# A change to a kernel

A Trainium2 kernel in raw Bass. Each change is traced through the code before it is run; then its result is given, and at the end why.

## The inputs

The reference program's inputs, by name, type and shape:

~~~text
L0_attn_x: float32 [4, 1024, 128]
L0_attn_Wqkv_w: float32 [384, 128]
L0_attn_Wqkv_b: float32 [384]
L0_attn_gn_w: float32 [128]
L0_attn_gn_b: float32 [128]
L0_attn_out_w: float32 [128, 128]
L0_attn_out_b: float32 [128]
L0_ffn_router_w: float32 [16, 128]
L0_ffn_bias: float32 [16]
L0_ffn_gate_w: float32 [16, 128, 128]
L0_ffn_up_w: float32 [16, 128, 128]
L0_ffn_down_w: float32 [16, 128, 128]
L0_ffn_sh_gate_w: float32 [128, 256]
L0_ffn_sh_up_w: float32 [128, 256]
L0_ffn_sh_down_w: float32 [256, 128]
~~~

## The kernel

This version passes the check below. Parts that the changes do not touch are left out, as marked.

~~~python
from contextlib import ExitStack
import concourse.bass as bass
from concourse import mybir
F32 = mybir.dt.float32
F32R = mybir.dt.float32r
ALU = mybir.AluOpType
ACT = mybir.ActivationFunctionType
AX = mybir.AxisListType
P = 128
HEAD = 4
EPS = 1e-5
GROUPS, PER_GROUP = 4, 4
# ... lines 13 to 16 left out
TILES = BLOCK // P
NEAR_ZERO = 2.0 ** -24
TAKEN = -2.0 ** 126
FIRSTS = (3.0e38, 2.5e38, 2.0e38, 1.5e38)
def macaron_kernel(nc, x, Wqkv_w, Wqkv_b, gn_w, gn_b, out_w, out_b, router_w, bias,
                   gate_w, up_w, down_w, sh_gate_w, sh_up_w, sh_down_w, out):
    BATCH, SEQ, D = x.shape
    E = router_w.shape[0]
    UNITS = SHARED + E
    PAIR = 2 * UNITS
    BT = SEQ // P
# ... lines 28 to 31 left out
    ATT0, ATT1 = 2, BATCH + 2
# ... lines 33 to 43 left out
    SQUARE = 32
    ATT_OPS = 18
    ATT_ACT = 9
    ATT_PE = 8
    GROUP_OPS = 6
    assert D == P and BT * P == SEQ and NBLK == 2 * BATCH and E == GROUPS * PER_GROUP
    x_v = x.rearrange("b (p j) d -> b p j d", j=BT)
    out_v = out.rearrange("b (p h j) d -> b h p j d", h=2, j=TILES)
    ctx = ExitStack()
    with ctx:
        def sb(name, shape, dt=F32):
            return ctx.enter_context(nc.sbuf_tensor(name, shape, dt))
        def pb(name):
            return ctx.enter_context(nc.psum_tensor(name, [P, 512], F32))
        def sem(name):
            return ctx.enter_context(nc.semaphore(name))
        X = sb("X", [P, BATCH * BT, P])
        W_in = sb("W_in", [P, UNITS, 3, P])
        W_hi = sb("W_hi", [P, UNITS, 3, P], F32R)
        W_lo = sb("W_lo", [P, UNITS, 3, P], F32R)
        XT = sb("XT", [P, BLOCK])
        XT_hi = sb("XT_hi", [P, 2, BLOCK], F32R)
        XT_lo = sb("XT_lo", [P, 2, BLOCK], F32R)
        S = sb("S", [P, 2, BLOCK])
# ... lines 68 to 72 left out
        YT = sb("YT", [P, BLOCK])
# ... lines 74 to 83 left out
        XN = sb("XN", [P, TILES, P])
# ... lines 85 to 100 left out
        ones = sb("ones", [P, P])
        ident = sb("ident", [P, P])
        warm = sb("warm", [P, 1])
        half = sb("half", [P, BT])
        before = sb("before", [P, TILES, GROUPS, GROUPS])
        blk1 = sb("blk1", [P, P])
        R_in = sb("R_in", [E, P])
        RT = sb("RT", [P, E])
# ... lines 109 to 114 left out
        WkT = sb("WkT", [P, P])
        WvT = sb("WvT", [P, P])
        WoT = sb("WoT", [P, P])
        bk = sb("bk", [P, 1])
        bvb = sb("bvb", [P, P])
        bob = sb("bob", [P, P])
        gw = sb("gw", [P, 1])
        gb = sb("gb", [P, 1])
        ast = sb("ast", [P, BT, 6])
        adiff = sb("adiff", [P, BT])
        asq = sb("asq", [P, BT])
        anmean = sb("anmean", [P, BT])
# ... lines 127 to 136 stand in the diff
        Gn = sb("Gn", [P, P])
        Gc = sb("Gc", [P, P + 1])
        Mf = sb("Mf", [P, P])
        Mm = sb("Mm", [P, P])
        AT = sb("AT", [P, P + 1])
        Am = sb("Am", [P, P])
        columns = sb("columns", [P, 2, SQUARE])
        across = sb("across", [P, SQUARE])
        head_sums = sb("head_sums", [P, SQUARE // HEAD])
        dev = sb("dev", [P, 1])
        gvar = sb("gvar", [P, 1])
        dmean = sb("dmean", [P, 1])
        grstd = sb("grstd", [P, 1])
        gsc1 = sb("gsc1", [P, 1])
        zb = sb("zb", [P, P])
        ATs = sb("ATs", [P, P])
# ... lines 153 to 158 stand in the diff
        gateP = [pb("gateP0"), pb("gateP1")]
        upP = [pb("upP0"), pb("upP1")]
        yP = pb("yP")
        prepP = pb("prepP")
        backP = pb("backP")
        attP = pb("attP")
        combT = nc.dram_tensor("combT", [STEPS, E, BLOCK], F32, kind="Internal").ap()
        x_rows = nc.dram_tensor("x_rows", [STEPS, BLOCK, P], F32, kind="Internal").ap()
        y_rows = nc.dram_tensor("y_rows", [STEPS, BLOCK, P], F32, kind="Internal").ap()
        xa_rows = nc.dram_tensor("xa_rows", [BATCH, SEQ, P], F32, kind="Internal").ap()
        x_first, x_rest = sem("x_first"), sem("x_rest")
        w_in = [sem(f"w_in{i}") for i in range(1 + E // ESEM)]
        router_in, small_in = sem("router_in"), sem("small_in")
        ebias_in, x_second, x_third = sem("ebias_in"), sem("x_second"), sem("x_third")
        const_seq = sem("const_seq")
        w_hi_done, w_lo_done = sem("w_hi_done"), sem("w_lo_done")
        setup_psum, setup_sb = sem("setup_psum"), sem("setup_sb")
        gate_done, up_done, down_done = sem("gate_done"), sem("up_done"), sem("down_done")
        silu_done, mul_done = sem("silu_done"), sem("mul_done")
        gate_weighted = sem("gate_weighted")
        high_done, low_done = sem("high_done"), sem("low_done")
        y_copied, y_turned, x_updated = sem("y_copied"), sem("y_turned"), sem("x_updated")
        y_stored, y_in, rows_stored, rows_in = sem("y_stored"), sem("y_in"), sem("rows_stored"), sem("rows_in")
        stats_seq, rstd_ready, xn_ready = sem("stats_seq"), sem("rstd_ready"), sem("xn_ready")
        xt_done, xt_hi_ready, xt_lo_ready = sem("xt_done"), sem("xt_hi_ready"), sem("xt_lo_ready")
        xt_ready = sem("xt_ready")
        logits_done, silu_route, route_seq = sem("logits_done"), sem("silu_route"), sem("route_seq")
        router_split, logits_turned, logits_summed = sem("router_split"), sem("logits_turned"), sem("logits_summed")
        norm_seq = sem("norm_seq")
        row_added = sem("row_added")
        ct_done, ct_ready, ct_stored = sem("ct_done"), sem("ct_ready"), sem("ct_stored")
        spread_done = sem("spread_done")
        cb_in = [sem(f"cb_in{i}") for i in range(E // CSEM)]
        stored = sem("stored")
        up_half, mul_half, high_half, low_half = sem("up_half"), sem("mul_half"), sem("high_half"), sem("low_half")
        y_half, y_back_half, x_half = sem("y_half"), sem("y_back_half"), sem("x_half")
        att_seq = sem("att_seq")
# ... lines 196 to 202 stand in the diff
        first_turned, first_copied, first_high = sem("first_turned"), sem("first_copied"), sem("first_high")
        down_in, down_hi_done, down_lo_done = sem("down_in"), sem("down_hi_done"), sem("down_lo_done")
        spread_square = sem("spread_square")
        block = ctx.enter_context(nc.Block())
        first_up = (upP[0], upP[1], attP, yP, upP[0], upP[1])
        first_weights = (backP, prepP, backP, attP)
        HALVES = (slice(0, BLOCK // 2), slice(BLOCK // 2, BLOCK))
        def unit_at(step, w):
# ... lines 211 to 221 left out
        def _(sp):
            sp.dma_start(X[:, 0:TILES, :], x_v[0][:, 0:TILES, :]).then_inc(x_first, 16)
            sp.dma_start(R_in[:, :], router_w).then_inc(router_in, 16)
            sp.dma_start(ebias[:, :], bias.unsqueeze(0).broadcast_to([P, E])).then_inc(ebias_in, 16)
            sp.dma_start(X[:, TILES:BT, :], x_v[0][:, TILES:BT, :]).then_inc(x_second, 16)
            for i, w in enumerate((sh_gate_w, sh_up_w)):
                sp.dma_start(W_in[:, 0:SHARED, i, :],
                             w.rearrange("d (s f) -> d s f", s=SHARED)).then_inc(w_in[0], 16)
            for g in range(E // ESEM):
                if g == 1:
                    sp.dma_start(W_in[:, 0:SHARED, 2, :],
                                 sh_down_w.rearrange("(s f) d -> f s d", s=SHARED)).then_inc(down_in, 16)
                for i, w in enumerate((gate_w, up_w, down_w)):
                    sp.dma_start(W_in[:, SHARED + g * ESEM:SHARED + (g + 1) * ESEM, i, :],
                                 w[g * ESEM:(g + 1) * ESEM].rearrange("e k m -> k e m")
                                 ).then_inc(w_in[1 + g], 16)
            sp.dma_start(X[:, BT:2 * BT, :], x_v[1]).then_inc(x_third, 16)
            small = ((Wq[:, 0:P], Wqkv_w[0:P]),
# ... lines 240 to 246 left out
                        (bvb[:, :], Wqkv_b[2 * P:3 * P].unsqueeze(0).broadcast_to([P, P])),
                        (bob[:, :], out_b.unsqueeze(0).broadcast_to([P, P])))
            def spread_weights(t):
                sp.wait_ge(ct_ready, t + 1)
                if t < 2:
                    sp.dma_start(combT[t].rearrange("e (j p) -> (e j) p", p=P),
                                 CT).then_inc(ct_stored, 16)
                else:
                    squares = combT[t].rearrange("e (j a c) -> a (e j) c", j=TILES, c=SQUARE)
                    for a in range(P // SQUARE):
                        sp.dma_start(squares[a].rearrange("(m r) c -> r m c", r=SQUARE),
                                     CTB[a * SQUARE:(a + 1) * SQUARE, :].rearrange("r (m c) -> r m c", c=SQUARE)
                                     ).then_inc(ct_stored, 16)
            def load_weights(t):
                sp.wait_ge(ct_stored, weights_stored(t))
                for g in range(SPREAD // CSEM if t == 0 else 0, E // CSEM):
                    if t > 0:
                        sp.wait_ge(gate_weighted, E * (t - 1) + (g + 1) * CSEM)
                    src = combT[t:t + 1, g * CSEM:(g + 1) * CSEM, :]
                    sp.dma_start(CB[:, g * CSEM:(g + 1) * CSEM, :],
                                 src.broadcast_to([P, CSEM, BLOCK])).then_inc(cb_in[g], 16)
            def turn_output(t):
                sp.wait_ge(y_turned, t + 1)
                squares = y_rows[t].rearrange("(m c) (b r) -> b c m r", c=SQUARE, r=SQUARE)
                for b in range(P // SQUARE):
                    sp.dma_start(squares[b], YB[b * SQUARE:(b + 1) * SQUARE, :]
                                 .rearrange("c (m r) -> c m r", r=SQUARE)).then_inc(y_stored, 16)
                sp.wait_ge(y_stored, 64 * (t + 1))
                if t > 0:
                    sp.wait_ge(x_updated, t)
                sp.dma_start(YP[:, :, :], y_rows[t].rearrange("(j p) d -> p j d", p=P)).then_inc(y_in, 16)
            def store_rows(t):
                sp.wait_ge(xn_ready, 2 * (t + 1))
                sp.dma_start(x_rows[t].rearrange("(j p) d -> p j d", p=P),
                             XN[:, :, :]).then_inc(rows_stored, 16)
            def load_squares(t):
                sp.wait_ge(rows_stored, 16 * (t - 2))
                sp.wait_ge(xt_ready, t)
                squares = x_rows[t].rearrange("(m c) (b r) -> b c m r", c=SQUARE, r=SQUARE)
                for b in range(P // SQUARE):
# ... lines 287 to 295 stand in the diff
                    sp.wait_ge(w_lo_done, UNITS)
                else:
                    sp.wait_ge(xat_ready, 2 * b)
                squares = xa_rows[b].rearrange("(m c) (b r) -> b c m r", c=SQUARE, r=SQUARE)
                for i in range(P // SQUARE):
                    sp.dma_start(XAB[i * SQUARE:(i + 1) * SQUARE, :].rearrange("c (m r) -> c m r", r=SQUARE),
                                 squares[i]).then_inc(xa_in, 16)
            def store(t):
                sp.wait_ge(x_updated, t + 1)
                blk = t - NBLK
                sp.dma_start(out_v[blk // 2, blk % 2],
                             X[:, blk * TILES:(blk + 1) * TILES, :]).then_inc(stored, 16)
            spread_weights(0)
            load_weights(0)
            for b in range(2, BATCH):
                sp.dma_start(X[:, b * BT:(b + 1) * BT, :], x_v[b]).then_inc(x_rest, 16)
            for dst, src in small:
                sp.dma_start(dst, src).then_inc(small_in, 16)
            spread_weights(1)
            load_weights(1)
            for t in range(1, STEPS):
                turn_output(t - 1)
                attention = t % 2 == 0 and ATT0 <= t // 2 < ATT1
                if attention:
                    store_attention_rows(t // 2 - ATT0)
# ... lines 321 to 324 left out
                if attention:
                    load_attention_squares(t // 2 - ATT0)
# ... lines 327 to 331 left out
            for h in range(2):
                sp.wait_ge(x_half, h + 1)
                tiles = slice(h * TILES // 2, (h + 1) * TILES // 2)
                sp.dma_start(out_v[BATCH - 1, 1][:, tiles, :],
                             X[:, (NBLK - 1) * TILES:NBLK * TILES, :][:, tiles, :]).then_inc(stored, 16)
            sp.wait_ge(stored, 16 * (NBLK + 1))
        @block.gpsimd
        def _(pool):
            def split_low(unit):
                pool.wait_ge(w_hi_done, unit + 1)
                pool.tensor_tensor(W_lo[:, unit, :, :], W_in[:, unit, :, :],
                                   W_hi[:, unit, :, :].bitcast(F32),
                                   ALU.subtract).then_inc(w_lo_done, 1)
            def split_activations(n, slot):
                pool.wait_ge(high_done, n + 1)
                pool.tensor_tensor(A_lo[:, slot, :], A[:, slot, :], A_hi[:, slot, :].bitcast(F32),
                                   ALU.subtract).then_inc(low_done, 1)
# ... lines 349 to 358 left out
            def residual(t, blk):
                pool.wait_ge(y_in, 16 * (t + 1))
                xb = X[:, blk * TILES:(blk + 1) * TILES, :]
                pool.tensor_tensor(xb, xb, YP[:, :, :], ALU.add).then_inc(x_updated, 1)
            def next_low(t, q):
                pool.wait_ge(xt_hi_ready, t + 1)
                pool.tensor_tensor(XT_lo[:, q, :], XT[:, :], XT_hi[:, q, :].bitcast(F32),
                                   ALU.subtract).then_inc(xt_lo_ready, 1)
            pool.memset(ident[:, :], 0.0).then_inc(const_seq, 1)
            pool.memset(half[:, :], -0.5).then_inc(const_seq, 1)
            pool.memset(ones[:, :], 1.0).then_inc(const_seq, 1)
# ... lines 370 to 374 left out
            pool.memset(Gc[:, :], 0.0).then_inc(const_seq, 1)
# ... lines 376 to 389 left out
            def pair(p, first, attention, last):
                n = PAIR * p
                for u in range(PAIR):
                    w, s = u % UNITS, u // UNITS
                    early = first and s == 0
                    if early and u == 0:
                        pool.wait_ge(down_hi_done, 1)
                        pool.tensor_tensor(W_lo[:, 0:SHARED, 2, :], W_in[:, 0:SHARED, 2, :],
                                           W_hi[:, 0:SHARED, 2, :].bitcast(F32),
                                           ALU.subtract).then_inc(down_lo_done, 1)
                    if early and u in SPLIT_AT:
                        split_low(SPLIT_AT[u])
                    if first and u == 13:
# ... lines 403 to 410 stand in the diff
                        residual(2 * p + s - 1, 2 * ((p - 1 + s) % BATCH) + (1 - s))
                    if w == 0 and not early and not (last and s == 1):
                        next_low(2 * p + s + 1, (s + 1) % 2)
                    if attention and u == 5:
                        pool.wait_ge(att_seq, ATT_OPS * (p - ATT0) + 6)
                        pool.tensor_tensor(arstd[:, :], avar[:, :], half[:, :],
                                           ALU.pow).then_inc(att_pow, 1)
# ... lines 418 to 423 stand in the diff
                                           ALU.pow).then_inc(att_pow, 1)
                    if not (first and u == 0):
                        split_activations(n + u - 1, (u - 1) % SLOTS)
                    if attention and u in (33, 34):
                        g = u - 33
                        if g == 0:
                            pool.wait_ge(att_seq, ATT_OPS * (p - ATT0 + 1))
                        xb = X[:, bass.ds((p - ATT0) * BT + g * TILES, TILES), :]
                        pool.tensor_tensor(xb, xb, brow[:, :].unsqueeze(1).broadcast_to([P, TILES, P]),
                                           ALU.add).then_inc(row_added, 1)
            pool.wait_ge(w_hi_done, SHARED)
            pool.tensor_tensor(W_lo[:, 0:SHARED, 0:2, :], W_in[:, 0:SHARED, 0:2, :],
                               W_hi[:, 0:SHARED, 0:2, :].bitcast(F32), ALU.subtract).then_inc(w_lo_done, SHARED)
# ... lines 437 to 441 left out
            for p in range(1, ATT0):
                pair(p, False, False, False)
            for p in range(ATT0, ATT1):
# ... lines 445 to 449 left out
        def _(pe):
# ... lines 451 to 467 left out
            def transpose_next(t):
# ... lines 469 to 471 left out
                for j in range(TILES):
                    mm = pe.transpose(prepP[:, j * P:(j + 1) * P], XN[:, j, :], ident[:, :])
                mm.then_inc(xt_done, 1)
            def transpose_first():
                for h, bank in enumerate((prepP, upP[1])):
                    pe.wait_ge(xn_ready, h + 1)
                    for j in range(TILES // 2):
                        mm = pe.transpose(bank[:, j * P:(j + 1) * P], XN[:, h * TILES // 2 + j, :], ident[:, :])
                    if h == 0:
                        mm.then_inc(first_turned, 1)
                    else:
                        mm.then_inc(xt_done, 1)
            def logits(t):
                if t < 2:
# ... lines 486 to 490 left out
                    for j in range(TILES):
                        if t == 0 and j == TILES // 2:
                            pe.wait_ge(xt_ready, 1)
                        mm = pe.matmul(backP[:, j * E:(j + 1) * E], XT[:, j * P:(j + 1) * P], RT[:, :],
                                       start=True, stop=True)
                    mm.then_inc(logits_done, 1)
# ... lines 497 to 502 left out
                b = (t - 1) // 2 - ATT0
                if t % 2 and 0 < b <= BATCH:
                    pe.wait_ge(attended, 2 * b)
                router = RT4[:, :, :, :].rearrange("p a e i -> p (a e i)")
                pe.wait_ge(xt_hi_ready, t + 1)
                pe.matmul(backP[:, :], router, XT_hi[:, t % 2, :], start=True, stop=False)
                pe.wait_ge(xt_lo_ready, t + 1)
                pe.matmul(backP[:, :], router, XT_lo[:, t % 2, :], start=False, stop=True).then_inc(logits_done, 1)
            def transpose_weights(t):
                pe.wait_ge(route_seq, ROUTE_OPS * (t + 1))
                if isinstance(t, int) and t == 0:
                    pe.wait_ge(mul_done, 1)
# ... lines 515 to 535 stand in the diff
                    pe.matmul(attP[:, 2 * P:3 * P], Wq[:, 0:P], Mm[:, :],
                              start=True, stop=True).then_inc(att_pe, 1)
                if u == 21:
                    pe.wait_ge(att_act, ATT_ACT * b + 5)
                    pe.matmul(attP[:, 0:P + 1], Am[:, :], Gc[:, :], start=True, stop=True).then_inc(att_pe, 1)
                if u == 30:
                    pe.wait_ge(att_act, ATT_ACT * b + 8)
                    pe.matmul(attP[:, 0:P], ATs[:, :], WoT[:, :], start=True, stop=True)
                    pe.matmul(attP[:, P:2 * P], zb[:, :], WoT[:, :], start=True, stop=True).then_inc(att_pe, 1)
                if u == 33:
                    pe.wait_ge(att_act, ATT_ACT * b + 9)
                    for g, bank in enumerate((attP, backP)):
                        pe.wait_ge(xat_ready, 2 * b + 1 + g)
                        if g == 0:
                            pe.wait_ge(att_seq, v + 18)
                        for j in range(TILES):
                            mm = pe.matmul(bank[:, j * P:(j + 1) * P], XAT[:, g * TILES + j, :], Bm[:, :],
                                           start=True, stop=True)
                        mm.then_inc(att_pe, 1)
            def spread(e):
                for j in range(TILES):
                    c = e * TILES + j
                    mm = pe.transpose(first_weights[e][:, j * P:(j + 1) * P],
                                      comb[:, c:c + 1].broadcast_to([P, P]), ident[:, :])
                mm.then_inc(spread_done, 1)
            def keep_busy(count):
                for _ in range(count):
                    pe.matmul(yP[:, 0:P], ones[:, :], ones[:, :], start=True, stop=True)
# ... lines 564 to 604 left out
            def pair(p, first, attention, last):
                n, t0 = PAIR * p, 2 * p
                if first:
                    first_units()
                for u in range(6 if first else 0, PAIR + (LAG if last else 0)):
                    w, s = u % UNITS, u // UNITS
                    if u < PAIR:
                        if first and u < UNITS:
# ... lines 613 to 616 left out
                        for i, (dst, done, left) in enumerate(((gateP[u % 2], gate_done, left),
                                                               (upP[u % 2], up_done, (mul_done, n + u - 1)))):
                            if first and u == 6 and i == 0:
# ... lines 620 to 634 left out
                    if first and u == 20:
                        pe.wait_ge(small_in, 16 * 10)
                        pe.wait_ge(ct_ready, 2)
                        for i, matrix in enumerate((Wk_in, Wv_in, Wo_in)):
                            mm = pe.transpose(attP[:, i * P:(i + 1) * P], matrix[:, :], ident[:, :])
                        mm.then_inc(setup_psum, 1)
                    early = first and s == 0
                    if not (last and s >= 1):
                        if w == (7 if early else 1):
                            logits(t0 + s + 1)
                    if early and w == 17:
                        transpose_next(2)
                    if attention:
                        attention_stage(u, p - ATT0)
# ... lines 649 to 657 left out
            for p in range(1, ATT0):
                pair(p, False, False, False)
            for p in range(ATT0, ATT1):
# ... lines 661 to 664 left out
            for h, bank in enumerate((backP, prepP)):
                pe.wait_ge(y_half, h + 1)
                for j in range(h * TILES // 2, (h + 1) * TILES // 2):
                    mm = pe.transpose(bank[:, j * P:(j + 1) * P], YT[:, j * P:(j + 1) * P], ident[:, :])
                mm.then_inc(y_back_half, 1)
        @block.scalar
        def _(act):
            def split_high(unit):
                if unit >= SHARED and (unit - SHARED) % ESEM == 0:
                    act.wait_ge(w_in[1 + (unit - SHARED) // ESEM], 48)
                act.copy(W_hi[:, unit, :, :], W_in[:, unit, :, :]).then_inc(w_hi_done, 1)
            def split_shared_high():
                act.wait_ge(w_in[0], 32)
                act.copy(W_hi[:, 0:SHARED, 0:2, :], W_in[:, 0:SHARED, 0:2, :]).then_inc(w_hi_done, SHARED)
            def split_down_high():
                act.wait_ge(down_in, 16)
                act.copy(W_hi[:, 0:SHARED, 2, :], W_in[:, 0:SHARED, 2, :]).then_inc(down_hi_done, 1)
            def copy_y(t):
                act.wait_ge(down_done, UNITS * (t + 1))
                if isinstance(t, int) and t == STEPS - 1:
                    act.wait_ge(y_turned, t)
                    for h in range(2):
                        cols = HALVES[h]
                        act.copy(YT[:, cols], yP[:, cols]).then_inc(y_half, 1)
# ... lines 689 to 691 left out
                act.activation(YT[:, :], yP[:, :], ACT.Identity, scale=0.5).then_inc(y_copied, 1)
            def normalise(t, blk, part):
# ... lines 694 to 698 left out
                for j in range(part * TILES // 2, (part + 1) * TILES // 2):
                    ins = act.activation(XN[:, j, :], X[:, bass.ds(blk * TILES + j, 1), :]
                                         .rearrange("p o d -> p (o d)"), ACT.Identity,
                                         scale=rstd[:, j:j + 1], bias=shift[:, j:j + 1])
                ins.then_inc(xn_ready, 1)
            def next_full(t):
# ... lines 705 to 707 left out
                act.copy(XT[:, :], prepP[:, :]).then_inc(xt_ready, 1)
            def next_high(t, q):
                act.wait_ge(xt_ready, t + 1)
                act.copy(XT_hi[:, q, :], XT[:, :]).then_inc(xt_hi_ready, 1)
# ... lines 712 to 714 left out
            def copy_weights(t):
                act.wait_ge(ct_done, t + 1)
                if not (isinstance(t, int) and t == 0):
                    act.wait_ge(ct_stored, 16 * t)
                act.copy(CT, (upP[0], attP)[t][0:E * TILES, 0:P]).then_inc(ct_ready, 1)
            def attention_stage(u, b):
                if 6 <= u < 10:
                    if u == 6:
                        act.wait_ge(att_pow, 3 * b + 2)
                    for j in range(2 * (u - 6), 2 * (u - 5)):
# ... lines 725 to 741 stand in the diff
                    act.copy(Am[:, :], attP[:, 2 * P:3 * P]).then_inc(att_act, 1)
                if u == 29:
                    act.wait_ge(att_pow, 3 * b + 3)
                    act.activation(gsc1[:, :], grstd[:, :], ACT.Identity, scale=gw[:, :]).then_inc(att_act, 1)
                    act.wait_ge(att_act, ATT_ACT * b + 6)
                    act.activation(ATs[:, :], AT[:, 0:P], ACT.Identity,
                                   scale=gsc1[:, :]).then_inc(att_act, 1)
                    act.activation(zb[:, :], dmean[:, :].broadcast_to([P, P]), ACT.Identity,
                                   scale=gsc1[:, :], bias=gb[:, :]).then_inc(att_act, 1)
                if u == 31:
                    act.wait_ge(att_pe, ATT_PE * b + 6)
                    act.copy(Bm[:, :], attP[:, 0:P]).then_inc(att_act, 1)
            def round_high(n, v, filled):
                if isinstance(n, int) and n + v + 1 == PAIR * PAIRS:
                    act.wait_ge(down_done, n + v + 1 - SLOTS)
                    for h, cols in enumerate(HALVES):
                        act.wait_ge(mul_half, h + 1)
                        act.copy(A_hi[:, v % SLOTS, cols], A[:, v % SLOTS, cols]).then_inc(high_half, 1)
# ... lines 760 to 763 left out
                act.copy(A_hi[:, v % SLOTS, :], A[:, v % SLOTS, :]).then_inc(high_done, 1)
            HIGH_AT = {0: (3,), 1: (4, 5), 3: (6, 7, 8, 9), 4: (10,), 5: (11,), 7: (12,), 8: (13,),
                       9: (14,), 10: (15,), 11: (16,), 12: (17,)}
            def pair(p, first, attention, last):
                n, t0 = PAIR * p, 2 * p
                for u in range(PAIR + (LAG + 1 if last else 0)):
                    w, s = u % UNITS, u // UNITS
                    if w == LAG and not (first and s == 0):
                        copy_y(t0 + s - 1)
                    if u < PAIR:
                        act.wait_ge(gate_done, n + u + 1)
                        if unit_at(t0 + s, w) < SHARED:
                            if not (first and u < 2):
                                act.wait_ge(mul_done, n + u - 1)
                            dst = S[:, u % 2, :]
                        elif first and u < SHARED + SPREAD:
# ... lines 780 to 785 left out
                    if w == 0 and not first and not (last and s >= 1):
                        next_high(t0 + s + 1, (s + 1) % 2)
                    if first:
# ... lines 789 to 792 left out
                    if first and u == 6:
                        act.wait_ge(setup_sb, 1)
                        act.copy(RT4[:, :, :, 0], RT[:, :].unsqueeze(1).broadcast_to([P, P // SQUARE, E])
                                 ).then_inc(router_split, 1)
                    if first and u == 20:
                        act.wait_ge(setup_psum, 2)
                        for i, matrix in enumerate((WkT, WvT, WoT)):
                            act.copy(matrix[:, :], attP[:, i * P:(i + 1) * P]).then_inc(setup_sb, 1)
                    if first and u in (3, 4):
# ... lines 802 to 808 left out
                    elif u <= PAIR and not (first and u < 5):
                        round_high(n, u - 1, not (first and u - 1 < SLOTS))
                    early = first and s == 0
                    if not (last and s >= 1):
                        if first and u in (6, UNITS):
                            next_full(s + 1)
                        if first and u in (6, UNITS):
                            next_high(s + 1, (s + 1) % 2)
                        if w == (9 if early else 3):
# ... lines 818 to 825 stand in the diff
            act.wait_ge(const_seq, 2)
            act.activation(warm[:, :], half[:, 0:1], ACT.Silu)
            act.wait_ge(setup_psum, 1)
            act.copy(RT[:, :], attP[:, 3 * P:3 * P + E]).then_inc(setup_sb, 1)
            split_shared_high()
            for h, cols in enumerate(HALVES):
                if h == 0:
                    act.wait_ge(first_copied, 1)
                    act.copy(XT_hi[:, 0, cols], XT[:, cols]).then_inc(first_high, 1)
                else:
                    act.wait_ge(xt_ready, 1)
                    act.copy(XT_hi[:, 0, cols], XT[:, cols]).then_inc(xt_hi_ready, 1)
# ... lines 838 to 840 left out
            for p in range(1, ATT0):
                pair(p, False, False, False)
            for p in range(ATT0, ATT1):
# ... lines 844 to 848 left out
        def _(dve):
            def merge_stats(seq, base, halves, nmean_out, var_out, tmp):
                dve.wait_ge(seq, base + 1)
                dve.tensor_tensor(tmp[:, 0, :], halves[:, :, 1], halves[:, :, 4], ALU.add)
                dve.tensor_tensor(tmp[:, 1, :], halves[:, :, 1], halves[:, :, 4], ALU.subtract)
                dve.tensor_tensor(tmp[:, 2, :], halves[:, :, 2], halves[:, :, 5], ALU.add).then_inc(seq, 1)
# ... lines 855 to 857 left out
                dve.tensor_scalar(tmp[:, 4, :], tmp[:, 2, :], 1.0 / P, EPS, ALU.mult,
                                  ALU.add).then_inc(seq, 1)
                dve.wait_ge(seq, base + 3)
                dve.tensor_tensor(var_out, tmp[:, 3, :], tmp[:, 4, :], ALU.add).then_inc(seq, 1)
            def merge_in_psum(v, part):
                sums = attP[:, 0:2 * BT].rearrange("p (j c) -> p j c", c=2)
                diffp, within = attP[:, 2 * BT:3 * BT], attP[:, 3 * BT:4 * BT]
                means = ast[:, :, 1]
                if part == 0:
                    dve.wait_ge(att_seq, v + 1)
                    both = ast[:, :, :].rearrange("p j (h c) -> p j c h", h=2)[:, :, 1:3, :]
                    dve.tensor_reduce(sums, both, AX.X, ALU.add).then_inc(att_seq, 1)
                if part == 1:
                    dve.wait_ge(att_seq, v + 2)
                    for dst in (adiff[:, :], diffp):
                        ins = dve.scalar_tensor_tensor(dst, means, 2.0, sums[:, :, 0], ALU.mult, ALU.subtract)
                    ins.then_inc(att_seq, 1)
                    dve.tensor_scalar(anmean[:, :], sums[:, :, 0], -0.5, None, ALU.mult)
                    dve.tensor_scalar(within, sums[:, :, 1], 1.0 / P, EPS, ALU.mult,
                                      ALU.add).then_inc(att_seq, 1)
                if part == 2:
                    dve.wait_ge(att_seq, v + 3)
                    dve.scalar_tensor_tensor(asq[:, :], adiff[:, :], 0.25, diffp, ALU.mult,
                                             ALU.mult).then_inc(att_seq, 1)
                if part == 3:
                    dve.wait_ge(att_seq, v + 5)
                    dve.tensor_tensor(avar[:, :], asq[:, :], within, ALU.add).then_inc(att_seq, 1)
            def rows(t, blk):
                for j in range(TILES):
                    ins = dve.bn_stats(bst[:, j, :], X[:, bass.ds(blk * TILES + j, 1), :]
                                       .rearrange("p o d -> p (o d)"))
                ins.then_inc(stats_seq, 1)
            def next_stats(t, part):
# ... lines 891 to 895 left out
                if part == 0:
# ... lines 897 to 899 left out
                    dve.tensor_reduce(sums, both, AX.X, ALU.add).then_inc(stats_seq, 1)
                if part == 1:
                    dve.wait_ge(stats_seq, base + 2)
                    for dst in (parts[:, 0, :], diffp):
                        dve.scalar_tensor_tensor(dst, bst[:, :, 1], 2.0, sums[:, :, 0], ALU.mult, ALU.subtract)
                    dve.tensor_scalar(nmean[:, :], sums[:, :, 0], -0.5, None, ALU.mult)
                    dve.tensor_scalar(within, sums[:, :, 1], 1.0 / P, EPS, ALU.mult,
                                      ALU.add).then_inc(stats_seq, 1)
# ... lines 908 to 911 left out
                if part == 3:
                    dve.wait_ge(spread_square, t)
                    dve.tensor_tensor(vareps[:, :], parts[:, 1, :], within, ALU.add).then_inc(stats_seq, 1)
# ... lines 915 to 926 left out
            def turn_logits(t):
                dve.wait_ge(logits_done, t + 1)
                for a in range(P // SQUARE):
                    group = slice(a * SQUARE, (a + 1) * SQUARE)
                    own = backP[group, :].rearrange("p (j a c) -> p a j c", j=TILES, c=SQUARE)[:, a]
                    ins = dve.transpose(lgT[group, :].rearrange("p (j c) -> p j c", c=SQUARE), own)
                ins.then_inc(logits_turned, 1)
            def sum_logits(t):
                dve.wait_ge(logits_turned, t - 1)
                dve.tensor_reduce(prepP[:, 0:TILES * E], lgT[:, :].rearrange("p (k i) -> p k i", i=2), AX.X,
                                  ALU.add).then_inc(logits_summed, 1)
            def route(t, part):
# ... lines 939 to 950 left out
                if part == 1:
# ... lines 952 to 954 left out
                    dve.scalar_tensor_tensor(lg[:, :, :].rearrange("p t e -> p (t e)"), near_f, NEAR_ZERO,
                                             flat, ALU.mult, ALU.add).then_inc(route_seq, 1)
# ... lines 957 to 963 left out
                if part == 4:
                    dve.wait_ge(route_seq, base + 4)
                    for dst in (sel[:, :, :], selp):
                        dve.tensor_tensor(dst, score, ebias[:, :].unsqueeze(1).broadcast_to([P, TILES, E]),
                                          ALU.add).then_inc(route_seq, 1)
                if part == 5:
# ... lines 970 to 972 left out
                    dve.tensor_tensor(pairs3[:, :, 0:2], sel4[:, :, 0:2], selp4[:, :, 2:4],
                                      ALU.add).then_inc(route_seq, 1)
                if part == 6:
                    dve.wait_ge(route_seq, base + 7)
                    dve.tensor_reduce(pairs3[:, :, 2], hi2[:, :, :], AX.X, ALU.add).then_inc(route_seq, 1)
                if part == 7:
                    dve.wait_ge(route_seq, base + 9)
                    dve.tensor_reduce(gsc[:, :, :].rearrange("p t g -> p (t g)"), pairs3[:, :, :],
                                      AX.X, ALU.max).then_inc(route_seq, 1)
                    dve.tensor_reduce(gscp.rearrange("p t g -> p (t g)"), pairs3[:, :, :],
                                      AX.X, ALU.max).then_inc(route_seq, 1)
# ... lines 984 to 994 left out
                if part == 10:
                    dve.wait_ge(route_seq, base + 14)
                    dve.tensor_reduce(grank, ahead[:, :, :, :, :].rearrange("p t g a h -> p (t g) (a h)"),
                                      AX.X, ALU.add).then_inc(route_seq, 1)
# ... lines 999 to 1007 left out
                if part == 13:
# ... lines 1009 to 1013 left out
                    dve.scalar_tensor_tensor(mk, gm, -1.0, pk, ALU.add, ALU.add).then_inc(route_seq, 1)
                if part == 14:
                    dve.wait_ge(route_seq, base + 18)
                    for j in range(TILES):
                        ins = dve.max(top8[:, j, :], masked[:, j, :])
                    ins.then_inc(route_seq, 1)
                if part == 15:
                    dve.wait_ge(route_seq, base + 19)
                    for j in range(TILES):
                        ins = dve.match_replace(left8[:, j, :], top8[:, j, :], masked[:, j, :], TAKEN)
                    ins.then_inc(route_seq, 1)
# ... lines 1025 to 1028 left out
                if part == 17:
                    dve.wait_ge(route_seq, base + 21)
                    dve.tensor_reduce(wsump, wsel, AX.X, ALU.add).then_inc(norm_seq, 1)
                if part == 18:
                    dve.wait_ge(norm_seq, 3 * t + 1)
                    dve.tensor_scalar(wsum[:, :], wsump, 1e-20, None, ALU.add).then_inc(norm_seq, 1)
# ... lines 1035 to 1060 left out
            def group_across(b, i):
                dve.wait_ge(att_seq, ATT_OPS * b + 14 + 2 * i)
                dve.transpose(across[:, :], columns[:, i, :]).then_inc(group_seq, 1)
            def group_sums(b, i):
                dve.wait_ge(group_seq, GROUP_OPS * b + 3 * i + 1)
                dve.tensor_reduce(head_sums[:, :], across[:, :].rearrange("p (g c) -> p g c", c=HEAD), AX.X,
                                  ALU.add).then_inc(group_seq, 1)
# ... lines 1068 to 1072 left out
            def attention_between(u, b):
                if u in (3, 4):
                    merge_in_psum(ATT_OPS * b, 2 * (u - 3))
# ... lines 1076 to 1079 left out
                if u == 25:
                    dve.wait_ge(group_seq, GROUP_OPS * b + 3)
                    dve.scalar_tensor_tensor(dmean[:, :], group_at(0), -1.0 / HEAD, AT[:, P:P + 1],
                                             ALU.mult, ALU.add)
                    dve.scalar_tensor_tensor(dev[:, :], group_at(0), -1.0 / HEAD, chmean, ALU.mult,
                                             ALU.add).then_inc(att_seq, 1)
# ... lines 1086 to 1089 left out
            def attention_stage(u, b):
                v = ATT_OPS * b
                if u < 3:
                    if u == 0:
                        dve.wait_ge(x_updated, 2 * b + 2)
                    for j in range(3 * u, min(3 * u + 3, BT)):
                        ins = dve.bn_stats(ast[:, j, :], X[:, bass.ds(b * BT + j, 1), :]
                                           .rearrange("p o d -> p (o d)"))
                    if u == 2:
# ... lines 1099 to 1114 stand in the diff
                    dve.scalar_tensor_tensor(Gc[:, 0:P], attP[:, 2 * P:3 * P], nmu[:, :], Gn[:, :],
                                             ALU.mult, ALU.add).then_inc(att_seq, 1)
                if u == 18:
                    dve.wait_ge(att_pe, ATT_PE * b + 3)
                    dve.scalar_tensor_tensor(attP[:, P:2 * P], rv[:, :], bk[:, :], attP[:, 0:P],
                                             ALU.mult, ALU.add).then_inc(att_seq, 1)
                    dve.wait_ge(att_seq, v + 11)
                    dve.tensor_tensor(Mm[:, :], attP[:, P:2 * P], blk1[:, :], ALU.mult).then_inc(att_seq, 1)
# ... lines 1123 to 1129 stand in the diff
                    dve.wait_ge(att_seq, v + 14)
                    dve.tensor_reduce(spread_var, quad[:, :], AX.X, ALU.add)
                if u == 24:
                    group_back(b, 0)
                if u == 25:
                    dve.wait_ge(att_seq, v + 15)
                    dve.scalar_tensor_tensor(dev2, dev[:, :], dev[:, :], spread_var,
                                             ALU.mult, ALU.add).then_inc(att_seq, 1)
                if u == 26:
                    group_sums(b, 1)
                if u == 27:
                    dve.wait_ge(group_seq, GROUP_OPS * b + 6)
                    dve.tensor_scalar(gvar[:, :], group_at(1), 1.0 / HEAD, EPS, ALU.mult,
                                      ALU.add).then_inc(att_seq, 1)
# ... lines 1144 to 1148 left out
                if u == 32:
                    dve.wait_ge(att_act, ATT_ACT * b + 9)
                    dve.tensor_tensor(brow[:, :], attP[:, P:2 * P], bob[:, :], ALU.add).then_inc(att_seq, 1)
                if u in (34, 35):
                    g, bank = u - 34, (attP, backP)[u - 34]
                    xb = X[:, bass.ds(b * BT + g * TILES, TILES), :].rearrange("p j d -> p (j d)")
                    dve.wait_ge(att_pe, ATT_PE * b + 7 + g)
                    dve.wait_ge(row_added, 2 * b + 1 + g)
                    dve.tensor_tensor(xb, bank[:, :], xb, ALU.add).then_inc(attended, 1)
# ... lines 1158 to 1188 left out
            def pair(p, first, attention, last):
                n, t0 = PAIR * p, 2 * p
                for u in range(PAIR):
                    w, s = u % UNITS, u // UNITS
                    early = first and s == 0
                    routed = not early and not (last and s == 1)
                    if w == 1 and not early and not last:
# ... lines 1196 to 1205 left out
                    if attention:
                        attention_between(u, p - ATT0)
                    if unit >= SHARED:
                        dve.wait_ge(gate_weighted, E * (t0 + s) + unit - SHARED + 1)
                    if last and u == PAIR - 1:
# ... lines 1211 to 1226 left out
                    if not (last and s == 1):
                        if early and u == 7:
                            dve.wait_ge(xt_hi_ready, 2)
                            dve.tensor_tensor(XT_lo[:, 1, :], prepP[:, :], XT_hi[:, 1, :].bitcast(F32),
                                              ALU.subtract).then_inc(xt_lo_ready, 1)
# ... lines 1232 to 1264 left out
            for j in range(TILES):
                ins = dve.tensor_scalar(XN[:, j, :], X[:, j, :], nmean[:, j:j + 1], rstd[:, j:j + 1],
# ... lines 1267 to 1339 left out
~~~

## The check

Each version is built for the chip and then run in the instruction-level simulator with its race detector on. The run must end, and the outputs must be finite and agree with the reference within bounds. A version can fail by a data race, a semaphore race, a deadlock, NaN or inf, wrong values, a read of memory that it has not written, or a refusal by the build. The simulator fills memory that was never written with NaN and refuses most reads of bytes that still belong to an earlier tile.

## Change 1, to the kernel above

~~~diff
--- before.py
+++ after.py
@@ -127,10 +127,8 @@
         avar = sb("avar", [P, BT])
         arstd = sb("arstd", [P, BT])
         ashift = sb("ashift", [P, BT])
-        XA = sb("XA", [P, BT, P + 1])
+        XH = sb("XH", [P, BT, 2, P], F32R)
         lgT = sb("lgT", [P, P])
-        GS = sb("GS", [P, P + 1])
-        s_row = sb("s_row", [P, P])
         nmu = sb("nmu", [P, 1])
         P1 = sb("P1", [P, P])
         rv = sb("rv", [P, P])
@@ -153,6 +151,11 @@
         Bm = P1
         quad = Gn
         XAB = W_in[:, 0:3, :, :].rearrange("p u i d -> p (u i d)")[:, 0:BT * P]
+        XA = W_in[:, 6:9, :, :].rearrange("p u i d -> p (u i) d")[:, 0:BT, :]
+        spare = W_in[:, 9:12, :, :].rearrange("p u i d -> p (u i d)")
+        XS = spare[:, 0:2 * P].rearrange("p (h d) -> p h d", h=2)
+        GS, Q, s_row, HL = (spare[:, 2 * P:3 * P], spare[:, 3 * P:4 * P], spare[:, 4 * P:5 * P],
+                            spare[:, 5 * P:6 * P + 1])
         XAT = W_in[:, 3:6, :, :].rearrange("p u i d -> p (u i) d")[:, 0:BT, :]
         brow = Mf
         chmean, dev2 = columns[:, 0, 0:1], columns[:, 1, 0:1]
@@ -196,7 +199,8 @@
         att_pow = sem("att_pow")
         att_pe = sem("att_pe")
         att_act = sem("att_act")
-        xa_ready = sem("xa_ready")
+        xa_half, xa_high, xa_low = sem("xa_half"), sem("xa_high"), sem("xa_low")
+        xa_summed, gram_seq = sem("xa_summed"), sem("gram_seq")
         xa_stored, xa_in, xat_ready = sem("xa_stored"), sem("xa_in"), sem("xat_ready")
         attended = sem("attended")
         group_seq = sem("group_seq")
@@ -287,9 +291,9 @@
                     sp.dma_start(XB[b * SQUARE:(b + 1) * SQUARE, :].rearrange("c (m r) -> c m r", r=SQUARE),
                                  squares[b]).then_inc(rows_in, 16)
             def store_attention_rows(b):
-                sp.wait_ge(xa_ready, b + 1)
+                sp.wait_ge(xa_half, 2 * (b + 1))
                 sp.dma_start(xa_rows[b].rearrange("(j p) d -> p j d", p=P),
-                             XA[:, :, 0:P]).then_inc(xa_stored, 16)
+                             XA[:, :, :]).then_inc(xa_stored, 16)
             def load_attention_squares(b):
                 sp.wait_ge(xa_stored, 16 * (b + 1))
                 if b == 0:
@@ -403,8 +407,6 @@
                         pool.wait_ge(router_split, 1)
                         pool.tensor_tensor(RT4[:, :, :, 1], RT[:, :].unsqueeze(1).broadcast_to([P, P // SQUARE, E]),
                                            RT4[:, :, :, 0].bitcast(F32), ALU.subtract).then_inc(router_split, 1)
-                    if first and u == 24:
-                        pool.memset(XA[:, :, :], 1.0)
                     if w == (14 if early else 3) and not last:
                         step_rstd(2 * p + s + 2)
                     if w == 13 and not early:
@@ -418,6 +420,12 @@
                         pool.wait_ge(att_pow, 3 * (p - ATT0) + 1)
                         pool.tensor_tensor(ashift[:, :], anmean[:, :], arstd[:, :],
                                            ALU.mult).then_inc(att_pow, 1)
+                    if attention and u in (9, 11):
+                        h = (u - 9) // 2
+                        pool.wait_ge(xa_high, 2 * (p - ATT0) + h + 1)
+                        half_tiles = slice(h * TILES, (h + 1) * TILES)
+                        pool.tensor_tensor(XH[:, half_tiles, 1, :], XA[:, half_tiles, :],
+                                           XH[:, half_tiles, 0, :].bitcast(F32), ALU.subtract).then_inc(xa_low, 1)
                     if attention and u == 28:
                         pool.wait_ge(att_seq, ATT_OPS * (p - ATT0) + 17)
                         pool.tensor_tensor(grstd[:, :], gvar[:, :], half[:, 0:1],
@@ -515,21 +523,28 @@
                 pe.transpose((upP[0], attP)[t][:, 0:P], comb[:, :], ident[:, :]).then_inc(ct_done, 1)
             def attention_stage(u, b):
                 v = ATT_OPS * b
-                if u == 11:
-                    pe.wait_ge(xa_ready, b + 1)
+                if u == 12:
+                    pe.wait_ge(xa_summed, 2 * (b + 1))
+                    for h in range(2):
+                        pe.matmul(attP[:, 2 * P:2 * P + 1], XS[:, h, :], ones[:, 0:1], start=(h == 0), stop=(h == 1))
+                    pe.wait_ge(xa_low, 2 * (b + 1))
                     for j in range(BT):
-                        mm = pe.matmul(attP[:, 0:P + 1], XA[:, j, 0:P], XA[:, j, :],
+                        mm = pe.matmul(attP[:, 0:2 * P], XH[:, j, 0, :], XH[:, j, :, :].rearrange("p h d -> p (h d)"),
                                        start=(j == 0), stop=(j == BT - 1))
                     mm.then_inc(att_pe, 1)
                 if u == 14:
-                    pe.wait_ge(att_act, ATT_ACT * b + 3)
-                    pe.matmul(attP[:, 0:P], GS[:, 0:P], WvT[:, :], start=True, stop=True)
+                    pe.wait_ge(att_act, ATT_ACT * b + 2)
+                    pe.wait_ge(gram_seq, 2 * (b + 1))
+                    pe.matmul(attP[:, 0:P], GS[:, :], WvT[:, :], start=True, stop=True)
                     pe.matmul(attP[:, P:2 * P], s_row[:, :], WvT[:, :], start=True, stop=True)
+                    pe.matmul(attP[:, 3 * P:4 * P], HL[:, 0:P], WkT[:, :], start=True, stop=True)
                     pe.matmul(attP[:, 2 * P:3 * P], s_row[:, :], ident[:, :],
                               start=True, stop=True).then_inc(att_pe, 1)
                 if u == 17:
                     pe.wait_ge(att_seq, v + 10)
-                    pe.matmul(attP[:, 0:P], WkT[:, :], P1[:, :], start=True, stop=True).then_inc(att_pe, 1)
+                    pe.matmul(attP[:, 0:P], WkT[:, :], P1[:, :], start=True, stop=False)
+                    pe.wait_ge(att_act, ATT_ACT * b + 3)
+                    pe.matmul(attP[:, 0:P], Q[:, :], WvT[:, :], start=False, stop=True).then_inc(att_pe, 1)
                 if u == 19:
                     pe.wait_ge(att_seq, v + 12)
                     pe.matmul(attP[:, 0:P + 1], Mm[:, :], Wq[:, :], start=True, stop=True)
@@ -725,17 +740,23 @@
                         ins = act.activation(XA[:, j, 0:P], X[:, bass.ds(b * BT + j, 1), :]
                                              .rearrange("p o d -> p (o d)"), ACT.Identity,
                                              scale=arstd[:, j:j + 1], bias=ashift[:, j:j + 1])
-                    if u == 9:
-                        ins.then_inc(xa_ready, 1)
-                if u == 12:
+                        if j % TILES == TILES - 1:
+                            ins.then_inc(xa_half, 1)
+                if u == 9:
+                    act.wait_ge(xa_half, 2 * (b + 1))
+                    act.copy(XH[:, TILES:BT, 0, :], XA[:, TILES:BT, :]).then_inc(xa_high, 1)
+                if u == 8:
+                    act.wait_ge(xa_half, 2 * b + 1)
+                    act.copy(XH[:, 0:TILES, 0, :], XA[:, 0:TILES, :]).then_inc(xa_high, 1)
+                if u == 13:
                     act.wait_ge(att_pe, ATT_PE * b + 1)
-                    act.copy(GS[:, :], attP[:, 0:P + 1]).then_inc(att_act, 1)
-                if u == 13:
+                    act.copy(HL[:, :], attP[:, P:2 * P + 1]).then_inc(att_act, 1)
                     act.wait_ge(att_act, ATT_ACT * b + 1)
                     act.activation(s_row[:, :], ones[:, :], ACT.Identity,
-                                   scale=GS[:, P:P + 1]).then_inc(att_act, 1)
-                    act.activation(Gn[:, :], attP[:, 0:P], ACT.Identity,
-                                   scale=1.0 / SEQ).then_inc(att_act, 1)
+                                   scale=HL[:, P:P + 1]).then_inc(att_act, 1)
+                if u == 16:
+                    act.wait_ge(att_seq, ATT_OPS * b + 10)
+                    act.copy(Q[:, :], attP[:, 3 * P:4 * P]).then_inc(att_act, 1)
                 if u == 20:
                     act.wait_ge(att_pe, ATT_PE * b + 4)
                     act.copy(AT[:, :], attP[:, 0:P + 1]).then_inc(att_act, 1)
@@ -818,8 +839,8 @@
                             route_silu(t0 + s + 1)
                         if early and w == 17:
                             copy_weights(1)
-                    if w in ((15, 16) if early else (10 if attention and s == 0 else 9,)) and not last:
-                        for part in (w - 15,) if early else (0, 1):
+                    if w in ((15, 16) if early else (10, 11) if attention and s == 0 else (9,)) and not last:
+                        for part in (w - 15,) if early else (w - 10,) if attention and s == 0 else (0, 1):
                             normalise(t0 + s + 2, 2 * ((p + 1) % BATCH) + s, part)
                     if attention:
                         attention_stage(u, p - ATT0)
@@ -1099,16 +1120,25 @@
                         ins.then_inc(att_seq, 1)
                 if u in (3, 4):
                     merge_in_psum(v, 2 * (u - 3) + 1)
+                if u in (8, 10):
+                    h = (u - 8) // 2
+                    dve.wait_ge(xa_half, 2 * b + h + 1)
+                    dve.tensor_reduce(XS[:, h, :], XA[:, h * TILES:(h + 1) * TILES, :].rearrange("p j d -> p d j"),
+                                      AX.X, ALU.add).then_inc(xa_summed, 1)
                 if u == 13:
                     dve.wait_ge(att_act, ATT_ACT * b + 1)
-                    dve.tensor_scalar(Gc[:, P:P + 1], GS[:, P:P + 1], 1.0 / SEQ, None,
+                    dve.tensor_tensor(GS[:, :], attP[:, 0:P], HL[:, 0:P], ALU.add).then_inc(gram_seq, 1)
+                    dve.scalar_tensor_tensor(Gn[:, :], HL[:, 0:P], 2.0, attP[:, 0:P], ALU.mult,
+                                             ALU.add).then_inc(gram_seq, 1)
+                    dve.tensor_scalar(Gc[:, P:P + 1], HL[:, P:P + 1], 1.0 / SEQ, None,
                                       ALU.mult).then_inc(att_seq, 1)
-                    dve.tensor_scalar(nmu[:, :], GS[:, P:P + 1], -1.0 / SEQ / SEQ, None,
+                    dve.tensor_scalar(nmu[:, :], HL[:, P:P + 1], -1.0 / SEQ, None,
                                       ALU.mult).then_inc(att_seq, 1)
                 if u == 15:
                     dve.wait_ge(att_pe, ATT_PE * b + 2)
                     dve.wait_ge(att_seq, v + 8)
-                    dve.scalar_tensor_tensor(P1[:, :], bvb[:, :], GS[:, P:P + 1], attP[:, 0:P],
+                    dve.wait_ge(gram_seq, 2 * (b + 1))
+                    dve.scalar_tensor_tensor(P1[:, :], bvb[:, :], HL[:, P:P + 1], attP[:, 0:P],
                                              ALU.mult, ALU.add)
                     dve.scalar_tensor_tensor(rv[:, :], bvb[:, :], float(SEQ), attP[:, P:2 * P],
                                              ALU.mult, ALU.add).then_inc(att_seq, 1)
@@ -1123,7 +1153,8 @@
                 if u == 22:
                     dve.wait_ge(att_pe, ATT_PE * b + 5)
                     dve.wait_ge(att_act, ATT_ACT * b + 5)
-                    dve.tensor_tensor(quad[:, :], attP[:, 0:P], AT[:, 0:P], ALU.mult).then_inc(att_seq, 1)
+                    dve.scalar_tensor_tensor(quad[:, :], attP[:, 0:P], 1.0 / SEQ, AT[:, 0:P], ALU.mult,
+                                             ALU.mult).then_inc(att_seq, 1)
                     dve.tensor_tensor(chmean, attP[:, P:P + 1], AT[:, P:P + 1],
                                       ALU.add).then_inc(att_seq, 1)
                 if u == 23:
~~~

### Trace

1. The diff in order.
   - Buffers: XA, GS and s_row leave their own tensors. XH [P, BT, 2, P] float32r is new. XA, XS, GS, Q, s_row and HL become views of W_in units 6 to 11.
   - Semaphores: xa_ready goes; xa_half, xa_high, xa_low, xa_summed and gram_seq come.
   - SP: the row store waits for xa_half 2(b+1).
   - Pool: the memset of XA goes; two subtractions fill XH[..., 1, :] at u 9 and 11.
   - PE: u 12 sums XS into attP column 256 and forms the Gram product in columns 0 to 255; u 14 gains a product in 3P:4P; u 17 accumulates a second product.
   - ACT: xa_half, two copies to XH, HL and s_row at u 13, Q at u 16; normalise moves to w 10 and 11.
   - DVE: XS at u 8 and 10; GS, Gn, Gc and nmu at u 13; HL in place of GS at u 15; quad scaled at u 22.

2. Views. BT is 8, as the u 6 to 9 loop covers two tiles per u. W_in units 6:9 hold 9·128 = 1152 floats and XA takes 1024. The spare view has 1152 too; XS takes 0:256, GS 256:384, Q 384:512, s_row 512:640, HL 640:769. Nothing overlaps; XAB is in units 0 to 2 and XAT in units 3 to 5. XH adds 8192 bytes per partition against 4128 + 516 + 512 removed, so growth is 3036 bytes; the total cannot be formed.

3. Could XA overwrite W_in while a weight split still reads it? ACT first writes XA in pair 2 after `act.wait_ge(att_pow, 3 * b + 2)`. That increment comes from Pool in pair 2, after the first pair's split_low calls, and PE consumed every W_lo before pair 2's gates. The splits are finished by then.

4. Does the ones column, formerly from the memset, have a source now? `attP[:, 2 * P:2 * P + 1]` gets XS[:, 0]ᵀ·1 + XS[:, 1]ᵀ·1, the column sum. The Gram group then opens with start=True in the same bank. The Trainium skill's PSUM page says first_mm clears bits and not data, and the sum group has already ended, so column 256 survives. HL copies columns 128 to 256, 129 wide, matching its shape.

5. Counters. xa_half goes up at j=3 (u 7) and j=7 (u 9). ACT u 8 waits for 2b+1 and u 9 for 2b+2, both met earlier in its own stream. xa_high feeds Pool u 9 and 11, xa_low feeds PE u 12 at 2(b+1). XS waits for 2b+1 and 2b+2. ATT_ACT: HL 1, s_row 2, Q 3, AT 4, Am 5, gsc1 6, ATs 7, zb 8, Bm 9, which agrees with 9. ATT_PE keeps one increment per stage. att_seq: stats 1, merges to 6, Gc column 7, nmu 8, rv 9, Gc 10, unchanged.

6. Mathematics. Let X = H + L. Columns 0:P hold HᵀH and P:2P hold HᵀL. GS = HH + HL; used as lhsT it gives (HH + HLᵀ)·WvT. Q = HLᵀ·WkT, so Qᵀ·WvT = Wk·HL·WvT, and the u 17 sum restores HH + HL + HLᵀ. Gn = HH + 2HL is not symmetric, but quad uses only the diagonal quadratic form, where it equals the symmetric one. nmu = −s/SEQ with the 1/SEQ moved to quad is consistent; the mean column stays s/SEQ. Values hold, the L·L term being tiny.

7. Could the waits form a cycle? PE u 12 needs Pool u 11 and DVE u 10, ACT u 13 needs PE u 12, DVE u 13 needs ACT u 13, PE u 14 needs DVE u 13, ACT u 16 needs DVE u 15, PE u 17 needs ACT u 16. Each dependency points to an earlier or equal u, and the equal one goes from ACT to DVE only. No cycle shows.

8. Bank attP, stage by stage. Merges on DVE at u 3 and 4 end with avar, which leads through att_pow, xa_half and xa_summed to PE u 12. At u 13 the ACT copy of HL ends before att_act 9b+1 releases DVE's reads; s_row touches no PSUM. PE u 14 waits for gram_seq 2(b+1) and att_act 9b+2, so both readers are done. DVE u 15 waits for att_pe 8b+2.

9. Stage u 16 and 17. ACT: `act.wait_ge(att_seq, ATT_OPS * b + 10)`, then `act.copy(Q[:, :], attP[:, 3 * P:4 * P])`. PE: `pe.wait_ge(att_seq, v + 10)`, then `pe.matmul(attP[:, 0:P], WkT[:, :], P1[:, :], start=True, stop=False)`, and only afterwards `pe.wait_ge(att_act, ATT_ACT * b + 3)`. For b = 0 both are released by att_seq = 10, DVE's Gc write at u 15. The ACT read and first PE write then touch one bank, all 128 partitions, with neither waiting for the other. Columns 384:512 and 0:128 are disjoint, but the skill's PSUM page says TensorE write against ScalarE read on one bank and quadrant collides even at disjoint columns.

10. Does another wait order them? Before attention_stage(17), PE's gate and up products for u 17 reuse the banks of u 15: the printed up wait is mul_done n+16, the product of unit 15. ACT's silu for 15 comes before its stage 16, so this does not imply Q is copied. A down product for v = 17−LAG needs a round_high that ACT issues at u = 18−LAG; only LAG = 1 would place it after Q, and LAG's value is left out. HIGH_AT and the separate A_lo stage suggest a larger lag. In the other direction, ACT u 16 needs gate_done n+17, which precedes PE's stage 17. No printed line orders the pair. The same holds for b = 1 and the last b.

11. Remaining: Q is written before the second matmul, closed by att_act 9b+3. P1 and rv are ahead of att_seq 9 on DVE. HL's rewrite for b+1 follows the whole chain of b. These close.

12. Weighing. The unordered ACT read and PE write in bank attP is the one fault found, repeated in each attention pair; values, counts and progress look right. The forecast is a PSUM bank conflict reported as a race; the doubt is whether a left-out lag wait orders it or disjoint columns escape the report.

Verdict before the run: it fails with a data race (chance of passing: 17 in 100).

### Result

The version failed with a data race.

~~~text
PsumBankConflict: PSUM bank conflict (core 0): PE WRITE(attP) and the earlier Activation READ(attP) both use PSUM bank 7, partitions 0-31, and nothing orders them: the earlier instruction is Activation instruction #259 and engine PE is only synchronized with Activation instructions through #255.
Prior Instruction I-5924 : ACT TensorCopy wait:S[att_seq]>=10 out=[dt.float32@W_in_set+3840:[[6912, 128], [1, 128]]] in=[dt.float32@attP_set+384:[[512, 128], [1, 128]]]  update:S[att_act]++1
Current Instruction I-2703 :  PE Matmult wait:S[att_seq]>=10 out=[dt.float32@attP_set:[[512, 128], [1, 128]]] in=[dt.float32@P1_set:[[128, 128], [1, 128]], dt.float32@WkT_set:[[128, 128], [1, 128]]] start_tensor_calc=True stop_tensor_calc=False tile_size=(128, 128) tile_position=(0, 0) 
~~~

## Trying a fix

Step 9 found this fault. The earlier Activation instruction #259 is the Q copy from `attP_set+384`, PE's write is the opening `WkT`/`P1` matmul, and both wait only for `att_seq>=10`. PE is synchronized only through #255, so the `att_act` wait must precede that matmul.

~~~diff
--- before.py
+++ after.py
@@ -543,6 +543,6 @@
                 if u == 17:
                     pe.wait_ge(att_seq, v + 10)
+                    pe.wait_ge(att_act, ATT_ACT * b + 3)
                     pe.matmul(attP[:, 0:P], WkT[:, :], P1[:, :], start=True, stop=False)
-                    pe.wait_ge(att_act, ATT_ACT * b + 3)
                     pe.matmul(attP[:, 0:P], Q[:, :], WvT[:, :], start=False, stop=True).then_inc(att_pe, 1)
                 if u == 19:
~~~

The third `att_act` increment of each b completes the Q copy, so both u 17 matmuls now follow the bank read. ACT stage 16 needs only DVE's stage 15 and earlier PE work, so the moved wait adds no cycle; no count or space changes. The remaining risk is a later fault hidden by this stop, in stages 18 to 35, a second attention pair, or the numerical bounds. The printed chains look closed, so passing is likely. Chance of passing: 84 in 100.

The patched version passed the check.

The run confirms that moving the wait clears the conflict and that nothing later in the check fails; the patched version was not run on a chip. The patch cures the fault: no PE write of stage 17 can start before the Q copy is complete. It gives up only the overlap of that copy with the first product; every part of the change stays. The kept `att_seq` wait is now implied by the `att_act` wait.

## Why change 1 failed

The deciding rule is in the Trainium skill's PSUM page: two engines may not use one bank and quadrant at once, even at disjoint columns. That page measures an error and mostly wrong read data for overlapping accesses, so a chip would be harmed whenever the two overlap. Before the change, ACT's last `attP` read ahead of this product was at u 13, and PE had already waited for it at u 14.

The trace in hindsight. The forecast was right. Steps 9 and 10 decided it: step 9 found the late att_act wait, and step 10 looked for any other order. Recounted, one detail is false: step 5 says that ATT_PE keeps one increment per stage, but the loop over the two banks at u 33 gives two, so seven stages make the 8; the change leaves that total as it was, and the forecast does not rest on it. Step 10 rested on the left-out value of LAG, with a guess that it is larger than 1; the message settles that nothing orders the pair. It also settles the doubt in step 12 whether disjoint columns escape the report: they do not. Step 6's values and step 7's progress are supported by the patched version passing, in the simulator only.

To carry over. When a change adds an evacuating copy from a PSUM bank and splits the next product there into an accumulating pair, check that the wait for the copy stands before the first matmul, even if the columns are disjoint and only the second reads the copied data.
